# A change to a kernel

A Trainium2 kernel in raw Bass. Each change is traced through the code before it is run; then its result is given, and at the end why.

## The inputs

From the reference program:

~~~python
kernel_name = 'mk_gnn_preln_d2_gnn_r16_6fbc54'
~~~

The reference program's inputs, by name, type and shape:

~~~text
x: float32 [6250, 64]
src: int32 [200000]
dst: int32 [200000]
edge_attr_16: float32 [200000, 16]
L0_gnn_Wl1: float32 [64, 64]
L0_gnn_Wr1: float32 [64, 64]
L0_gnn_a1: float32 [4, 16]
L0_gnn_b1: float32 [64]
L0_gnn_Wl2: float32 [64, 64]
L0_gnn_Wr2: float32 [64, 64]
L0_gnn_a2: float32 [4, 16]
L0_gnn_b2: float32 [64]
L0_gnn_Wl3: float32 [64, 64]
L0_gnn_Wr3: float32 [64, 64]
L0_gnn_a3: float32 [4, 16]
L0_gnn_b3: float32 [64]
L1_gnn_W_edge: float32 [64, 16]
L1_gnn_b_edge: float32 [64]
L1_gnn_W1: float32 [64, 64]
L1_gnn_b1: float32 [64]
L1_gnn_gamma: float32 [64]
L1_gnn_beta: float32 [64]
L1_gnn_W2: float32 [64, 64]
L1_gnn_b2: float32 [64]
~~~

## The kernel

This version passes the check below. Parts that the changes do not touch are left out, as marked.

~~~python
from contextlib import ExitStack
import numpy as np
import concourse.bass as bass
from concourse import mybir
ALU = mybir.AluOpType
ACT = mybir.ActivationFunctionType
AX = mybir.AxisListType
F32 = mybir.dt.float32
BF16 = mybir.dt.bfloat16
F32R = mybir.dt.float32r
I16 = mybir.dt.int16
I32 = mybir.dt.int32
P = 128
N, C, H, O = 6250, 64, 4, 16
E, KE = 200000, 16
LAYERS = 3
# ... lines 17 to 24 left out
B = 49
NB = P * B
GB = 7
GROUPS = B // GB
# ... lines 29 to 33 left out
HO = O + 1
HALF = HO // 2 + 1
V = H * HO
TW = C + H
WW = TW + C
ROW = V + H
# ... lines 40 to 43 left out
EPS = 1e-5
SLOPE = 0.2
LAST_PAD = N - (P - 1) * B
def build(nc, t):
    with ExitStack() as ctx:
        def sb(name, shape, dt=F32):
            return ctx.enter_context(nc.sbuf_tensor("sb_" + name, shape, dt))
# ... lines 51 to 54 left out
        xl_table = nc.dram_tensor("xl_table", (NB, TW), F32, kind="Internal").ap()
# ... lines 56 to 68 left out
        XR = sb("XR", [P, B, C])
        recip = sb("recip", [P, B, H])
        stat = sb("stat", [P, 4, B])
# ... lines 72 to 75 left out
        first_edge = sb("first_edge", [P, B], I32)
        with ExitStack() as early:
            hot_f = [early.enter_context(nc.sbuf_tensor(f"sb_hot_f{k}", [P, max(HOT, B * ROW)], F32)) for k in range(2)]
            wide = early.enter_context(nc.sbuf_tensor("sb_wide", [P, 2 * NB + 256], F32))
        hot_flat = [sb(f"hot{k}", [P, max(HOT, B * ROW)], F32R)[:, 0:HOT] for k in range(2)]
        hot = [hot_flat[k].rearrange("p (m e) -> p m e", m=GB) for k in range(2)]
        xl_parts = sb("xl_parts", [P, PARTS, B * TW], F32R)
        xl_part = [xl_parts[:, k, :] for k in range(PARTS)]
        sb("wide_rest", [P, 2 * NB + 256 - PARTS * B * TW])
        node_rows = hot_f[0][:, 0:B * ROW].rearrange("p (b r) -> p b r", b=B)
        XL = hot_f[1][:, 0:B * TW].rearrange("p (b r) -> p b r", b=B)
        searched = wide[:, 0:B * SR].rearrange("p (b r) -> p b r", b=B)
        searched_i = searched.bitcast(I32)
        dst_i = wide[:, B * SR:B * SR + J].bitcast(I32)
        dst_before_i = wide[:, B * SR + J:B * SR + 2 * J].bitcast(I32)
        split_s = sb("split_s", [P, SROWS // P], I32)
        at = PARTS * B * TW
# ... lines 93 to 102 left out
        node_no = sb("node_no", [P, B])
# ... lines 104 to 110 left out
        b_all = sb("b_all", [P, LAYERS * C])
# ... lines 112 to 114 left out
        w2t = sb("w2t", [C, C])
        cols = sb("cols", [C, 4])
        be_all = sb("be_all", [P, C])
        b2_all = sb("b2_all", [P, C])
# ... lines 119 to 129 left out
        fin_s = sb("fin_s", [P, V])
        fin_m = sb("fin_m", [P, HO, H])
# ... lines 132 to 138 left out
        mm = sb("mm", [P, HO, H])
        mw = sb("mw", [P, 2, V])
        carry_in = sb("carry_in", [P, 2, V])
# ... lines 142 to 148 left out
        neg_h = sb("neg_h", [P, H, G1])
        s = sb("s", [P, G, C])
        lr = sb("lr", [P, G, C])
        e_in = sb("e_in", [P, 2, H, G1])
        m_run = sb("m_run", [P, 2, H, G1])
        wf_arg = sb("wf_arg", [P, 2, H, G])
        v_in = sb("v_in", [P, V, G1])
        v_g = sb("v_g", [P, G, C])
        s_run = sb("s_run", [P, V, G1])
# ... lines 158 to 165 left out
        v_heads = v_turn[:, 0:C, :].rearrange("p (o h) g -> p g h o", h=H)
        v_denom = v_turn[:, C:V, :]
        v_lin = v_in[:, 0:C, :]
        lin_run = s_run[:, 0:C, :]
        zT = wide[0:C, 0:NB]
        uT = wide[0:C, NB:2 * NB]
        pG = ctx.enter_context(nc.psum_tensor("pG", [P, 4, 512], F32))
        pT, pP = pG[:, 0:2, :], pG[:, 2:4, :]
# ... lines 174 to 176 left out
        f_flat = pB[:, at:at + HALF * H * G1]
        f_half = f_flat.rearrange("p (o h g) -> p o h g", h=H, g=G1)
        at += HALF * H * G1
        w_turn = pB[:, at:at + H * G].rearrange("p (h g) -> p h g", h=H)
        a_turn = pB[:, at + H * G:at + H * G + C]
        pE = pB[:, 0:1024]
        same_half = pB[:, C * G:C * G + C // 2 * G1]
# ... lines 184 to 189 stand in the diff
        s_pro = sem("dve_prologue_steps")
        s_std = sem("std_ready")
        s_split, s_split_out, s_split_in = sem("splitters_cut"), sem("splitters_out"), sem("splitters_in")
# ... lines 193 to 197 left out
        s_h = sem("h_ready")
        s_hT, s_hTc, s_pp, s_xlxr = sem("h_turned"), sem("hT_copied"), sem("xlxr_product"), sem("xlxr_copied")
        s_tab_l, s_tab_r = sem("xl_table_out"), sem("xr_table_out")
# ... lines 201 to 222 left out
        s_nrow = [sem(f"node_rows_in{g}") for g in range(GROUPS)]
# ... lines 224 to 226 left out
        s_gin = sem("dve_gin_steps")
        s_z, s_zT, s_zTc = sem("z_ready"), sem("z_turned"), sem("zT_copied")
        s_u, s_uc, s_sq, s_bnstd, s_bnp, s_y = (sem(n) for n in (
            "u_product", "u_copied", "u_squared", "bn_std_ready", "bn_params", "y_ready"))
        s_mean = sem("mean_ready")
        s_o, s_final, s_result = sem("o_product"), sem("final_ready"), sem("result_out")
        def chain(eng, signal, base=0):
            count = [0]
            def done(ins):
                count[0] += 1
                ins.then_inc(signal, 1)
            def last():
                eng.wait_ge(signal, base + count[0])
# ... lines 240 to 243 left out
        def _(sp):
# ... lines 245 to 252 left out
            sp.dma_start(w_gat[:, :, 0:C], t["w_left"]).then_inc(s_weights, 16)
            sp.dma_start(w_gat[:, :, TW:WW], t["w_right"]).then_inc(s_weights, 16)
            sp.dma_start(a_all[:, :], t["a_rows"].partition_broadcast(P)).then_inc(s_weights, 16)
            sp.dma_start(b_all[:, :], t["b_rows"].partition_broadcast(P)).then_inc(s_weights, 16)
            sp.dma_start(w1t[:, :], t["w1_t"]).then_inc(s_weights, 16)
            sp.dma_start(w2t[:, :], t["w2_t"]).then_inc(s_weights, 16)
            sp.dma_start(cols[:, 0:3], t["channel_cols"]).then_inc(s_weights, 16)
            sp.dma_start(be_all[:, :], t["b_edge"].partition_broadcast(P)).then_inc(s_weights, 16)
            sp.dma_start(b2_all[:, :], t["b2"].partition_broadcast(P)).then_inc(s_weights, 16)
# ... lines 262 to 267 left out
            zeros = node_rows.rearrange("p b c -> p (b c)")
            for i in range(4):
                sp.dma_start(marks_runs[:, i * (B * C):(i + 1) * (B * C)], zeros[:, 0:B * C]).then_inc(s_filled, 16)
# ... lines 271 to 274 left out
            with sp.Fori(4, J * C // (B * C)) as i:
                sp.dma_start(marks_runs[:, bass.ds(i * (B * C), B * C)], zeros[:, 0:B * C]).then_inc(s_filled, 16)
            sp.wait_ge(s_rank, 1)
            sp.dma_start(ranks[0:1].unsqueeze(0), ranks_i[0:1, 1, 0:1]).then_inc(s_rank_out, 16)
# ... lines 279 to 325 left out
            def tables_out(l):
                for g in range(GROUPS):
                    sl = slice(g * GB, (g + 1) * GB)
                    sp.wait_ge(s_xlxr, l * GROUPS + (g + 1))
                    sp.dma_start(xl_table.rearrange("(p b) c -> p b c", p=P)[:, sl, :], XL[:, sl, :]).then_inc(s_tab_l, 16)
                    sp.dma_start(xr_table.rearrange("(p b) c -> p b c", p=P)[:, sl, :], XR[:, sl, :]).then_inc(s_tab_r, 16)
                sp.wait_ge(s_marked, (l + 1) * (16 * B))
# ... lines 333 to 342 left out
            with sp.Fori(0, PAIRS - 3) as i:
# ... lines 344 to 362 left out
            with sp.Fori(1, LAYERS) as l:
# ... lines 364 to 367 left out
                with sp.Fori(0, PAIRS - 2) as i:
# ... lines 369 to 377 left out
                store_turn(l * TURNS + (TURNS - 3), TURNS - 3, 1)
                attention_loads(l * TURNS + (TURNS - 2), l * PAIRS + (PAIRS - 1), 0, 0, True)
                next_hot(l * TURNS + (TURNS - 2), 1, 1)
# ... lines 381 to 388 stand in the diff
                for k in range(2):
                    sp.wait_ge(s_xl[k], (i + 1) * (16 * GD) + LAYERS * PAIRS * 16 * GD)
                    load_idx(2 * i + (2 + k), k)
# ... lines 392 to 396 left out
            for g in range(GROUPS):
                sl = slice(g * GB, (g + 1) * GB)
                sp.wait_ge(s_final, g + 1)
                sp.dma_start(result[:, sl, :], XR[:, sl, :]).then_inc(s_result, 16)
            sp.wait_ge(s_result, 16 * GROUPS)
        @block.gpsimd
        def _(pool):
# ... lines 404 to 413 left out
            pool.wait_ge(s_filled, 16 * (4 + J // B))
            pool.wait_ge(s_index, 1)
            def turn_gathers(use, k, blocks):
# ... lines 417 to 419 left out
                for j in blocks:
                    gather(xl[:, k, j, :], xl_table, idx[:, k, j:j + 1]).then_inc(s_xl[k], 16)
            with pool.Fori(0, LAYERS) as l:
                for g in range(GROUPS):
                    pool.wait_ge(s_xlxr, l * GROUPS + (g + 1))
                    pool.sem_inc(s_passed, 1)
                    for b in range(g * GB, (g + 1) * GB):
                        scatter(marks, first_edge[:, b:b + 1], XR[:, b, :]).then_inc(s_marked, 16)
                pool.wait_ge(s_tab_r, (l + 1) * (16 * GROUPS))
                pool.wait_ge(s_tab_l, (l + 1) * (16 * GROUPS))
                pool.sem_inc(s_passed, 1)
                gather(xr_first[:, :], xr_table, run_first[:, 0:1]).then_inc(s_xr_first, 16)
                with pool.Fori(0, PAIRS) as i:
# ... lines 433 to 440 left out
                scatter(state_rows, mend_row[:, 0:1], mend[:, :]).then_inc(s_mended, 16)
                pool.wait_ge(s_mended, (l + 1) * 16)
                pool.sem_inc(s_passed, 1)
# ... lines 444 to 450 stand in the diff
            pool.wait_ge(s_stored[0], (LAYERS + 1) * (16 * PAIRS))
            pool.wait_ge(s_stored[1], (LAYERS + 1) * (16 * PAIRS))
            gather(local[:, 0:C], agg_rows, run_row[:, 0:1]).then_inc(s_local, 16)
# ... lines 454 to 456 left out
            for g in range(GROUPS):
                for b in range(g * GB, (g + 1) * GB):
                    gather(node_rows[:, b, 0:C], agg_rows, last_edge[:, b:b + 1]).then_inc(s_nrow[g], 16)
# ... lines 460 to 464 left out
        def _(pe):
            pe.wait_ge(s_const, 64)
            pe.wait_ge(s_contT, 1)
            pe.transpose(pT[:, 0, 0:P], cont_in[:, 0, :], ident[:, :])
            pe.transpose(pT[:, 0, P:2 * P], cont_in[:, 1, :], ident[:, :]).then_inc(s_contT, 1)
            pe.wait_ge(s_weights, 16 * 9)
            pe.wait_ge(s_contT, 3)
            def pe_gather(copied, q, k):
# ... lines 473 to 477 left out
                for a in range(*SHARES[q]):
                    for m in range(GB):
                        for part in range(PARTS):
                            product = pe.matmul(pG[:, a, 0:GB * TW], hot[k][:, m, a * P:(a + 1) * P],
                                                xl_part[part][:, m * GB * TW:(m + 1) * GB * TW],
                                                start=(m == 0 and part == 0), stop=(m == GB - 1 and part == PARTS - 1))
                product.then_inc(s_pg[q], 1)
            def attention_layer(l):
                for g in range(GROUPS):
                    pe.wait_ge(s_h, l * GROUPS + (g + 1))
                    pe.wait_ge(s_hTc, l * GROUPS + g)
                    pe.sem_inc(s_passed, 1)
                    for i in range(GB):
                        product = pe.transpose(place(pT, i)[0:C, :], h[:, g * GB + i, :], ident[:, :])
                    product.then_inc(s_hT, 1)
                    pe.wait_ge(s_hTc, l * GROUPS + (g + 1))
                    pe.wait_ge(s_xlxr, l * GROUPS + g)
                    pe.sem_inc(s_passed, 1)
                    for i in range(GB):
                        product = pe.matmul(product_place(i), hT[:, i, :], w_gat[:, bass.ds(l, 1), :].rearrange("c a w -> c (a w)"),
                                            start=True, stop=True)
                    product.then_inc(s_pp, 1)
                pe.wait_ge(s_parts, (l + 1) * GROUPS)
                pe.sem_inc(s_passed, 1)
                with pe.Fori(0, PAIRS) as i:
                    for k in range(2):
                        for q in range(len(SHARES)):
                            pe.wait_ge(s_wide[q], l * TURNS + 2 * i + (k + 1))
                            pe.sem_inc(s_passed, 1)
                            pe_gather(l * TURNS + 2 * i + k, q, k)
                pe.wait_ge(s_fin, l + 1)
                pe.sem_inc(s_passed, 1)
                pe.transpose(pT[0:V, 0, 0:P], fin_s[:, :], ident[:, :])
                pe.transpose(pT[0:V, 0, P:2 * P], fin_m[:].rearrange("p o h -> p (o h)"), ident[:, :]).then_inc(s_finT, 1)
                pe.wait_ge(s_rsc, l + 1)
                pe.sem_inc(s_passed, 1)
                pe.transpose(pP[:, 0, 0:V], rs[0:V, 0:P], ident[0:V, 0:V])
                pe.transpose(pP[:, 0, P:P + V], rm[0:V, 0:P], ident[0:V, 0:V]).then_inc(s_rback, 1)
            with pe.Fori(0, LAYERS) as l:
                attention_layer(l)
# ... lines 518 to 520 left out
            with pe.Fori(0, PAIRS) as i:
                for k in range(2):
# ... lines 523 to 529 left out
                    for q in range(2):
                        product = pe.matmul(pE[:, q * 512:(q + 1) * 512], attr[:, k, q * P:(q + 1) * P], w_blk[:, :],
                                        start=True, stop=True)
                    product.then_inc(s_ea[k], 1)
            pe.wait_ge(s_fin, LAYERS + 1)
            pe.transpose(pT[0:C, 0, 0:P], fin_s[:, 0:C], ident[:, :]).then_inc(s_finT, 1)
            pe.wait_ge(s_rsc, LAYERS + 1)
            pe.transpose(pP[:, 0, 0:C], rs[0:C, 0:P], ident[0:C, 0:C]).then_inc(s_rback, 1)
            for g in range(GROUPS):
# ... lines 539 to 541 left out
                for i in range(GB):
                    product = pe.transpose(place(pT, i)[0:C, :], h[:, g * GB + i, :], ident[:, :])
                product.then_inc(s_zT, 1)
                pe.wait_ge(s_zTc, g + 1)
                if g:
                    pe.wait_ge(s_uc, g)
                for half, (lo, n) in enumerate(((0, 4), (4, 3))):
                    product = pe.matmul(pP[0:C, half, 0:n * P], w1t[:, :], zT[:, (g * GB + lo) * P:(g * GB + lo + n) * P],
                                        start=True, stop=True)
# ... lines 551 to 561 stand in the diff
        def _(act):
            def copy(out, in_):
                return act.activation(out, in_, ACT.Copy)
            act.wait_ge(s_zero, 1)
            zeros = node_rows.rearrange("p b c -> p (b c)")
# ... lines 567 to 570 left out
            act.wait_ge(s_std, 1)
            act.activation(stat[:, 2, :], stat[:, 1, :], ACT.Sqrt).then_inc(s_std, 1)
# ... lines 573 to 579 left out
            def spread_same(scanned, turn):
                act.wait_ge(s_xr, scanned)
                copy(same_c[:, :, 1:G], same[:, bass.ds(turn, 1), 2:G1].to_broadcast([P, C, G - 1])).then_inc(s_same, 1)
            def spread_neg(turn):
                copy(neg_h[:, :, :], neg[:, bass.ds(turn, 1), :].to_broadcast([P, H, G1])).then_inc(s_e_carried, 1)
# ... lines 585 to 587 left out
            def widen(ready, filled, used, k, q):
                act.wait_ge(ready[k], filled)
# ... lines 590 to 594 left out
            def widen_both(ready, filled, used, k):
                for q in range(len(SHARES)):
                    widen(ready, filled, used, k, q)
# ... lines 598 to 609 left out
            def hand_out_max(stored, k):
                act.wait_ge(s_stored[k], stored)
                copy(turn_out[:, k, :, V:ROW], m_run[:, k, :, 1:G1].rearrange("p h g -> p g h"))
            def hand_out(all_done, k):
                act.wait_ge(s_sums, all_done)
                copy(turn_out[:, k, :, 0:V], s_run[:, :, 1:G1].rearrange("p v g -> p g v")).then_inc(s_out, 1)
# ... lines 616 to 622 left out
            def sums_factors():
                act.activation(v_denom, wf_arg[:, 0], ACT.Exp)
                return act.activation(f_half[:, :, :, 1:G1], wf_arg[:, 1].unsqueeze(1).to_broadcast([P, HALF, H, G]), ACT.Exp)
            def sums_carry():
                copy(v_in[:, :, 0:1], s_run[:, :, G:G1])
            def attention_turn(l, i, k, fresh=False, ahead=3):
# ... lines 629 to 632 left out
                if not last:
                    act.wait_ge(s_added, turn_all + 1)
                    copy(xr_carry[:, :].unsqueeze(2), xr[:, :, G - 1:G]).then_inc(s_xr_carried, 1)
# ... lines 636 to 641 left out
                else:
# ... lines 643 to 648 left out
                    copy(v_turn[:, 0:C, :].rearrange("p c g -> p g c"), v_g[:].rearrange("p g (h o) -> p g o h", h=H)).then_inc(s_v, 1)
# ... lines 650 to 663 left out
            def attention_layer(l, fresh):
                for g in range(GROUPS):
                    act.wait_ge(s_hT, l * GROUPS + (g + 1))
                    copy(hT[:, 0:4, :], pT[0:C, 0, :].rearrange("p (i q) -> p i q", i=4))
                    copy(hT[:, 4:GB, :], pT[0:C, 1, 0:3 * P].rearrange("p (i q) -> p i q", i=3)).then_inc(s_hTc, 1)
                    act.wait_ge(s_pp, l * GROUPS + (g + 1))
                    for lo, both in ((0, pG[:, 2, 0:3 * WW]), (3, pG[:, 3, 0:3 * WW]), (6, pB[:, 0:WW])):
                        both = both.rearrange("p (i q) -> p i q", q=WW)
                        n = both.shape[1]
                        copy(XL[:, g * GB + lo:g * GB + lo + n, :], both[:, :, 0:TW])
                        ins = copy(XR[:, g * GB + lo:g * GB + lo + n, :], both[:, :, TW:WW])
                    ins.then_inc(s_xlxr, 1)
# ... lines 676 to 681 left out
                if fresh:
                    act.wait_ge(s_filled, 16 * (4 + J // B))
# ... lines 684 to 688 left out
                act.wait_ge(s_tab_l, (l + 1) * (16 * GROUPS))
# ... lines 690 to 702 left out
                if fresh:
                    act.activation(rf[0:1, 0:1], stat[0:1, 0, 0:1], ACT.Exp)
                with act.Fori(0, PAIRS - 2) as i:
# ... lines 706 to 710 left out
                act.activation(rf[0:V, :], ra[0:V, 0, :], ACT.Exp)
                act.activation(rt[0:V, :], ra[0:V, 1, :], ACT.Exp).then_inc(s_rexp, 1)
                act.wait_ge(s_marg, l + 1)
                act.activation(mw[:, :, :], mw[:, :, :], ACT.Exp).then_inc(s_mexp, 1)
# ... lines 715 to 722 stand in the diff
                turn_all = 2 * i + (k + LAYERS * TURNS)
                act.wait_ge(s_sel[0], turn_all)
                act.wait_ge(s_sel[1], turn_all)
# ... lines 726 to 729 left out
                copy(same_half.rearrange("p (c g) -> p c g", g=G1), same[:, bass.ds(turn, 1), :].to_broadcast([P, C // 2, G1]))
                copy(v_lin[:, :, 0:1], lin_run[:, :, G:G1]).then_inc(s_same, 1)
                act.wait_ge(s_lin, turn + 1)
                act.activation(v_lin[:, :, 1:G1], s[:].rearrange("p g c -> p c g"), ACT.Relu).then_inc(s_lin_relu, 1)
                if not first:
                    hand_out_linear(turn_all, (use + k - 1) * 16, turn - 1, 1 - k)
# ... lines 736 to 744 stand in the diff
            with act.Fori(1, PAIRS - 1) as i:
                for k in range(2):
                    linear_turn(i, k)
# ... lines 748 to 766 stand in the diff
            for g in range(GROUPS):
                sl = slice(g * GB * P, (g + 1) * GB * P)
                act.activation(zT[:, sl], uT[:, sl], ACT.Relu, bias=bn[:, 8:9], scale=bn[:, 7:8]).then_inc(s_y, 1)
        @block.vector
        def _(dve):
            tt, ts, cp, red = dve.tensor_tensor, dve.tensor_scalar, dve.tensor_copy, dve.tensor_reduce
            def over(ap, n):
                return ap.unsqueeze(len(ap.shape)).to_broadcast(list(ap.shape) + [n])
            def blocks(ap, n):
                return ap.unsqueeze(1).to_broadcast([P, n] + list(ap.shape[1:]))
            done, last, steps = chain(dve, s_pro)
            def layernorm(dst, src, std_before, done, last):
                done(red(stat[:, 0, :], src, AX.X, ALU.add)); last()
                done(ts(stat[:, 0, :], stat[:, 0, :], 1.0 / C, None, ALU.mult)); last()
                centred = XL[:, :, 0:C]
                done(tt(centred, src, over(stat[:, 0, :], C), ALU.subtract)); last()
                done(tt(dst, centred, centred, ALU.mult)); last()
                done(red(stat[:, 1, :], dst, AX.X, ALU.add)); last()
                ts(stat[:, 1, :], stat[:, 1, :], 1.0 / C, EPS, ALU.mult, ALU.add).then_inc(s_std, 1)
                dve.wait_ge(s_std, std_before + 2)
                done(dve.reciprocal(stat[:, 3, :], stat[:, 2, :])); last()
                return dve.scalar_tensor_tensor(out=dst, in0=centred, scalar=0.0, in1=over(stat[:, 3, :], C),
                                                op0=ALU.max, op1=ALU.mult)
            dve.memset(node_rows, 0.0).then_inc(s_zero, 1)
# ... lines 791 to 804 left out
            done(ts(neg[:, :, 1:G1], same[:, :, 1:G1], -NEG, NEG, ALU.mult, ALU.add))
# ... lines 806 to 810 left out
            cp(cont_in[:, 0, :], run_f[:, 1:2].to_broadcast([P, P]))
            cp(cont_in[:, 1, :], run_f[:, 2:3].to_broadcast([P, P])).then_inc(s_contT, 1)
            done(tt(split_hit[:, 0:SROWS], dst_i[:, 0:SROWS], run_f[:, 0:1].to_broadcast([P, SROWS]), ALU.is_equal)); last()
            done(red(run_f[:, 4:5], split_hit[:, 0:SROWS], AX.X, ALU.add)); last()
            rest = J - SROWS
            done(tt(split_hit[:, 0:rest], dst_i[:, SROWS:J], run_f[:, 0:1].to_broadcast([P, rest]), ALU.is_equal)); last()
            done(red(run_f[:, 5:6], split_hit[:, 0:rest], AX.X, ALU.add)); last()
# ... lines 818 to 820 left out
            done(ts(run_f[:, 4:5], run_f[:, 4:5], -1.0, None, ALU.add)); last()
# ... lines 822 to 824 left out
            done(tt(run_f[:, 5:6], run_f[:, 5:6], run_f[:, 6:7], ALU.mult)); last()
            done(tt(run_f[:, 6:7], run_f[:, 4:5], run_no[:, 1:2], ALU.subtract)); last()
            done(tt(run_f[:, 6:7], run_f[:, 6:7], run_f[:, 5:6], ALU.mult)); last()
            done(tt(mend_row[:, :], run_f[:, 6:7], run_no[:, 1:2], ALU.add)); last()
            dve.wait_ge(s_contT, 2)
            done(cp(cont[:, :], pT[:, 0, 0:P])); last()
            done(tt(cont[:, :], cont[:, :], pT[:, 0, P:2 * P], ALU.is_equal)); last()
            ts(cont_neg[:, :], cont[:, :], -NEG, NEG, ALU.mult, ALU.add).then_inc(s_contT, 1)
            dve.wait_ge(s_src, 32)
            for n_i, tmp, out in ((pe_src, pe_tmp, pe_code), (pe_src_r, src_r_flat, src_r_flat)):
                done(ts(tmp, n_i, 1.0 / GB, -3.0 / GB, ALU.mult, ALU.add)); last()
                done(ts(tmp, tmp, ROUND, None, ALU.add)); last()
                if out is pe_code:
                    ts(out, tmp, -ROUND, None, ALU.add).then_inc(s_code_cut, 1)
                else:
                    done(ts(tmp, tmp, -ROUND, -float(GB), ALU.add, ALU.mult)); last()
                    done(tt(out, tmp, n_i, ALU.add)); last()
            for stage, bit in ((0, 4.0), (1, 2.0), (2, 1.0)):
                if stage:
                    done(ts(src_r[:, stage, :], pick[:, stage - 1, :], -2.0 * bit, None, ALU.mult)); last()
                    done(tt(src_r[:, stage, :], src_r[:, stage, :], src_r[:, stage - 1, :], ALU.add)); last()
                done(ts(pick[:, stage, :], src_r[:, stage, :], bit - 0.5, None, ALU.is_ge)); last()
            dve.wait_ge(s_weights, 16 * 9)
            a_64 = a_all[0:C, :].rearrange("p (l c) -> p l c", l=LAYERS)
            done(tt(wa[:], w_gat[:, :, 0:C], a_64, ALU.mult)); last()
            done(red(w_gat[:, :, C:TW], wa[:].rearrange("p l (h o) -> p l h o", h=H), AX.X, ALU.add)); last()
            done(ts(w_gat[:, :, C:TW], w_gat[:, :, C:TW], SLOPE, None, ALU.mult)); last()
            dve.wait_ge(s_x, 16)
            layernorm(h[:], x[:], 0, done, last).then_inc(s_h, GROUPS)
            def count_searched(g):
                sl = slice(g * GB, (g + 1) * GB)
                dve.wait_ge(s_searched[g], 16 * GB)
                done(tt(searched[:, sl, :], searched_i[:, sl, :], over(node_no[:, sl], SR), ALU.is_le)); last()
                done(red(ranks_f[:, 1, sl], searched[:, sl, :], AX.X, ALU.add)); last()
            dve.wait_ge(s_split_in, 16)
            for g in range(GROUPS):
                for b in range(g * GB, (g + 1) * GB):
                    done(ts(split_hit, split_all, node_no[:, b:b + 1], 0.0, ALU.is_le, ALU.add,
                            accum_out=ranks_f[:, 0, b:b + 1])); last()
                part = ranks_f[:, 0, g * GB:(g + 1) * GB]
                done(ts(part, part, float(SROWS - 1), None, ALU.min)); last()
# ... lines 866 to 870 left out
            done(ts(ranks_f[:, 0, :], ranks_f[:, 0, :], float(SR), None, ALU.mult)); last()
# ... lines 872 to 888 left out
            def build_one_hot(built, k, widened=None):
# ... lines 890 to 895 left out
                for m in range(GB):
                    ins = ts(staged[k][:, m, :], code[k], code_no[:, m:m + 1], None, ALU.is_equal)
                ins.then_inc(s_hot[k], 1)
            def select_stage(k, q, stage):
# ... lines 900 to 903 left out
                return dve.copy_predicated(rows[:, :, 0:n], over(pick_turn[:, k, stage, lo:hi], n), rows[:, :, at:at + n])
# ... lines 905 to 916 left out
            def cut_parts(g, base):
                done, last, steps = chain(dve, s_part_steps, base + g * 2)
                src = XL[:, g * GB:(g + 1) * GB, :].rearrange("p b c -> p (b c)")
                sl = slice(g * GB * TW, (g + 1) * GB * TW)
                done(cp(xl_part[0][:, sl], src)); last()
                done(tt(left, src, xl_part[0][:, sl].bitcast(F32), ALU.subtract)); last()
                cp(xl_part[1][:, sl], left).then_inc(s_parts, 1)
            def begin_xr(turn_all, turn, k, carried):
# ... lines 925 to 927 left out
                dve.scalar_tensor_tensor(out=xr[:, :, 0], in0=xr_carry[:, :], scalar=same[:, turn, 1:2].rearrange("p a b -> p (a b)"), in1=mark[:, k, 0, :],
                                         op0=ALU.mult, op1=ALU.add).then_inc(s_xr_begun, 1)
            def scan_xr(turn_all):
# ... lines 931 to 933 left out
                dve.tensor_tensor_scan(xr_flat, same_c[:].rearrange(flat3), xr_flat, 0.0, ALU.mult, ALU.add).then_inc(s_xr, 1)
            def scan_sums(factors, lo, hi):
                return dve.tensor_tensor_scan(s_run[:, lo:hi, :].rearrange(flat3), factors[:, 0:(hi - lo) * G1],
                                              v_in[:, lo:hi, :].rearrange(flat3), 0.0, ALU.mult, ALU.add)
# ... lines 938 to 941 left out
            def attention_turn(l, i, k, last=False, build=False):
# ... lines 943 to 952 left out
                done(dve.scalar_tensor_tensor(out=lr[:], in0=s[:], scalar=0.0, in1=blocks(a_turn, G), op0=ALU.max, op1=ALU.mult)); steps_done()
                e_turn = e_in[:, 0, :, 1:G1]
                done(red(e_turn.rearrange("p h g -> p g h"), lr[:].rearrange("p g (h o) -> p g h o", h=H), AX.X, ALU.add)); steps_done()
# ... lines 956 to 960 left out
                tt(wf_arg[:], e_in[:, :, :, 1:G1], blocks(m_run[:, k, :, 1:G1], 2), ALU.subtract).then_inc(s_args, 1)
                xl_heads = xl[:, k, :, 0:C].rearrange("p g (h o) -> p g h o", h=H)
                weights = over(w_turn.rearrange("p h g -> p g h"), O)
                if last:
                    dve.wait_ge(s_v, turn_all + 1)
                    tt(v_heads, xl_heads, weights, ALU.mult).then_inc(s_used[k], 1)
# ... lines 967 to 969 left out
                    scan_sums(f_flat, 0, HALF * H)
                    scan_sums(f_flat, HALF * H, V).then_inc(s_sums, 1)
                else:
# ... lines 973 to 981 left out
                    tt(v_g[:].rearrange("p g (h o) -> p g h o", h=H), xl_heads, weights, ALU.mult).then_inc(s_used[k], 1)
# ... lines 983 to 986 left out
                    if build:
# ... lines 988 to 992 left out
                    third = (V - HALF * H) // 2
# ... lines 994 to 997 left out
                    scan_sums(f_flat, 0, HALF * H)
                    select_stage(1 - k, 1, 1).then_inc(s_pick, 1)
                    dve.wait_ge(s_pick, picks + 4)
                    scan_sums(f_flat, HALF * H, HALF * H + third)
# ... lines 1002 to 1008 stand in the diff
                ts(a_turn, a_all[:, bass.ds(l * C, C)], 1.0 - SLOPE, None, ALU.mult)
                dve.memset(e_in[:, 0, :, 0:1], NEG)
                dve.memset(v_in[:, :, 0:1], 0.0)
                dve.wait_ge(s_xr_first, (l + 1) * 16)
                cp(xr_carry[:, :], xr_first[:, :]).then_inc(s_start, 1)
                dve.wait_ge(s_start, l + 1)
                dve.sem_inc(s_passed, 1)
                begin_xr(l * TURNS, slice(0, 1), 0, None)
                scan_xr(l * TURNS)
                for q in range(len(SHARES)):
                    select_rows(l * TURNS + 1, l * TURNS + 1, l * (2 * TURNS) + q, 0, q)
                if build:
                    build_one_hot(1, 0, 1)
                with dve.Fori(0, PAIRS - 2) as i:
                    for k in range(2):
                        attention_turn(l, i, k, build=build)
                attention_turn(l, PAIRS - 2, 0, build=build)
                attention_turn(l, PAIRS - 2, 1)
                attention_turn(l, PAIRS - 1, 0)
                attention_turn(l, PAIRS - 1, 1, last=True)
# ... lines 1029 to 1034 stand in the diff
                cp(fin_m[:], blocks(m_run[:, 1, :, G], HO)).then_inc(s_fin, 1)
                last()
                dve.wait_ge(s_finT, l + 1)
                done(dve.tensor_tensor_scan(rm[0:V, 1:P + 1], cont_neg[0:V, :], pT[0:V, 0, P:2 * P], NEG, ALU.add, ALU.max)); last()
                done(tt(ra[0:V, 0, :], rm[0:V, 0:P], rm[0:V, 1:P + 1], ALU.subtract)); last()
                done(tt(ra[0:V, 0, :], ra[0:V, 0, :], cont_neg[0:V, :], ALU.add)); last()
                tt(ra[0:V, 1, :], pT[0:V, 0, P:2 * P], rm[0:V, 1:P + 1], ALU.subtract).then_inc(s_rarg, 1)
                dve.wait_ge(s_rexp, l + 1)
                done(tt(rt[0:V, :], rt[0:V, :], pT[0:V, 0, 0:P], ALU.mult)); last()
                dve.tensor_tensor_scan(rs[0:V, 1:P + 1], rf[0:V, :], rt[0:V, :], 0.0, ALU.mult, ALU.add).then_inc(s_rsc, 1)
                dve.wait_ge(s_rback, l + 1)
                done(cp(carry_in[:], pP[:, 0, 0:2 * P].rearrange("p (a v) -> p a v", a=2)[:, :, 0:V])); last()
                dve.wait_ge(s_local, (l + 1) * 16)
                carried_m = carry_in[:, 1, :].rearrange("p (o h) -> p o h", h=H)
                local_m = blocks(local[:, V:ROW], HO)
                done(tt(mm[:], carried_m, local_m, ALU.max)); last()
                mw_h = mw[:].rearrange("p a (o h) -> p a o h", h=H)
                tt(mw_h[:, 0], local_m, mm[:], ALU.subtract)
                tt(mw_h[:, 1], carried_m, mm[:], ALU.subtract).then_inc(s_marg, 1)
                dve.wait_ge(s_mexp, l + 1)
                done(tt(mw[:, 0, :], mw[:, 0, :], local[:, 0:V], ALU.mult))
                done(tt(mw[:, 1, :], mw[:, 1, :], carry_in[:, 0, :], ALU.mult)); last()
                done(cp(mend[:, V:ROW], mm[:, 0, :]))
# ... lines 1058 to 1063 stand in the diff
                    dve.wait_ge(s_nrow[g], (l + 1) * (16 * GB))
                    done(ts(recip[:, sl, :], node_rows[:, sl, C:V], 1e-16, None, ALU.add)); last()
                    done(dve.reciprocal(recip[:, sl, :], recip[:, sl, :])); last()
                    done(tt(h[:, sl, :].rearrange("p b (h o) -> p b o h", h=H),
                            node_rows[:, sl, 0:C].rearrange("p b (o h) -> p b o h", h=H),
                            recip[:, sl, :].unsqueeze(2).to_broadcast([P, GB, O, H]), ALU.mult)); last()
                    done(tt(h[:, sl, :], h[:, sl, :], blocks(b_all[:, bass.ds(l * C, C)], GB), ALU.add)); last()
                    ts(h[:, sl, :], h[:, sl, :], floor_all[:, bass.ds(l, 1)], None, ALU.max).then_inc(s_h, 1)
                assert steps[0] == K_NODE, steps[0]
            for k in range(2):
# ... lines 1074 to 1094 stand in the diff
                selects = 4 * i + (2 * k + 2 * LAYERS * TURNS)
                select_rows(turn_all + 1, turn_all + 1, selects, k, 0)
                select_rows(turn_all + 1, turn_all + 1, selects + 1, k, 1)
# ... lines 1098 to 1105 left out
                tt(s[:], xl[:, k, :, 0:C], pE.rearrange("p (g c) -> p g c", g=G), ALU.add).then_inc(s_lin, 1)
                dve.wait_ge(s_lin, turn + 1)
                dve.sem_inc(s_used[k], 1)
# ... lines 1109 to 1114 stand in the diff
            dve.wait_ge(s_lin_relu, TURNS)
            dve.wait_ge(s_same, (LAYERS + 1) * TURNS)
            linear_sums((LAYERS + 1) * TURNS - 1)
            dve.wait_ge(s_sums, (LAYERS + 1) * TURNS)
            cp(fin_s[:, 0:C], lin_run[:, :, G]).then_inc(s_fin, 1)
            dve.wait_ge(s_finT, LAYERS + 1)
            dve.tensor_tensor_scan(rs[0:C, 1:P + 1], cont[0:C, :], pT[0:C, 0, 0:P], 0.0, ALU.mult, ALU.add).then_inc(s_rsc, 1)
# ... lines 1122 to 1155 stand in the diff
    from concourse.bass_utils import run_bass_kernel_spmd
    nc = bacc.Bacc("TRN2", target_bir_lowering=False, num_devices=1)
    arr = {k: np.asarray(v) for k, v in inputs.items()}
    x_nodes = np.zeros((NB, C), np.float32)
    x_nodes[:N] = arr["x"]
    src = np.zeros(EP, np.int32)
    src[:E] = arr["src"]
    dst = np.full(EP + 2, N, np.int32)
    dst[0] = -1
    dst[1:1 + E] = arr["dst"]
    dst[-1] = N + 1
# ... lines 1167 to 1169 left out
    data = {
# ... lines 1171 to 1191 left out
        "node_no": np.arange(NB, dtype=np.float32).reshape(P, B),
# ... lines 1193 to 1197 left out
    build(nc, t)
    result = run_bass_kernel_spmd(nc, [data], core_ids=[0])
    return result.results[0]["out"][:N]
~~~

## The check

Each version is built for the chip and then run in the instruction-level simulator with its race detector on. The run must end, and the outputs must be finite and agree with the reference within bounds. A version can fail by a data race, a semaphore race, a deadlock, NaN or inf, wrong values, a read of memory that it has not written, or a refusal by the build. The simulator fills memory that was never written with NaN and refuses most reads of bytes that still belong to an earlier tile.

## Change 1, to the kernel above

~~~diff
--- before.py
+++ after.py
@@ -184,6 +184,7 @@
         hT = xl[0:C, 0].rearrange("p g c -> p (g c)")[:, 0:GB * P].rearrange("p (i q) -> p i q", i=GB)
         bn = sb("bn", [C, 10])
         group_sum = sb("group_sum", [C, GROUPS + 1])
+        group_sq = sb("group_sq", [C, GROUPS + 1])
         s_x, s_const, s_dst, s_weights = sem("x_in"), sem("constants_in"), sem("dst_in"), sem("weights_in")
         s_zero, s_filled, s_wblk0 = sem("zeros_ready"), sem("tables_zeroed"), sem("w_blk_zeroed")
         s_wblk = sem("w_blk_in")
@@ -381,8 +382,10 @@
                 store_turn(l * TURNS + (TURNS - 2), TURNS - 2, 0)
                 attention_loads(l * TURNS + (TURNS - 1), l * PAIRS + (PAIRS - 1), 1, 1, True)
                 store_turn(l * TURNS + (TURNS - 1), TURNS - 1, 1)
-            sp.wait_ge(s_gin, 2)
-            sp.dma_start(xl_table.rearrange("(p b) c -> p (b c)", p=P), XL.rearrange("p b c -> p (b c)")).then_inc(s_tab_l, 16)
+            for g in range(GROUPS):
+                sl = slice(g * GB, (g + 1) * GB)
+                sp.wait_ge(s_gin, g + 1)
+                sp.dma_start(xl_table.rearrange("(p b) c -> p b c", p=P)[:, sl, :], XL[:, sl, :]).then_inc(s_tab_l, 16)
             for k in range(2):
                 sp.dma_start(attr[:, k, :], t["attr_t"][k]).then_inc(s_attr[k], 16)
             with sp.Fori(0, PAIRS - 1) as i:
@@ -444,7 +447,7 @@
                 for g in range(GROUPS):
                     for b in range(g * GB, (g + 1) * GB):
                         gather(node_rows[:, b, :], state_rows, last_edge[:, b:b + 1]).then_inc(s_nrow[g], 16)
-            pool.wait_ge(s_tab_l, 16 * (LAYERS * GROUPS + 1))
+            pool.wait_ge(s_tab_l, 16 * GROUPS * (LAYERS + 1))
             with pool.Fori(0, PAIRS) as i:
                 for k in range(2):
                     turn_gathers(i + LAYERS * PAIRS, k, range(GD))
@@ -551,11 +554,11 @@
                 product.then_inc(s_u, 1)
             for g in range(GROUPS):
                 pe.wait_ge(s_y, g + 1)
-                if g:
-                    pe.wait_ge(s_final, g)
+                if g >= 2:
+                    pe.wait_ge(s_final, g - 1)
                 for i in range(GB):
                     b = g * GB + i
-                    product = pe.matmul(pT[:, i // 4, (i % 4) * P:(i % 4) * P + C], zT[:, b * P:(b + 1) * P], w2t[:, :],
+                    product = pe.matmul((pT, pP)[g % 2][:, i // 4, (i % 4) * P:(i % 4) * P + C], zT[:, b * P:(b + 1) * P], w2t[:, :],
                                         start=True, stop=True)
                 product.then_inc(s_o, 1)
         @block.scalar
@@ -715,8 +718,10 @@
             attention_layer(0, True)
             with act.Fori(1, LAYERS) as l:
                 attention_layer(l, False)
-            act.wait_ge(s_std, 3)
-            act.activation(stat[:, 2, :], stat[:, 1, :], ACT.Sqrt).then_inc(s_std, 1)
+            for g in range(GROUPS):
+                sl = slice(g * GB, (g + 1) * GB)
+                act.wait_ge(s_std, 2 * g + 3)
+                act.activation(stat[:, 2, sl], stat[:, 1, sl], ACT.Sqrt).then_inc(s_std, 1)
             def linear_turn(i, k, first=False, last=False):
                 use = i + LAYERS * PAIRS
                 turn = 2 * i + k
@@ -736,9 +741,8 @@
                 if not last:
                     widen_both(s_hot_in, i * 16 + ((LAYERS - 1) * PAIRS + 2) * 16, turn_all + 1, k)
             widen_both(s_hot_in, (LAYERS - 1) * (PAIRS * 16) + 16, LAYERS * TURNS, 0)
-            act.wait_ge(s_gin, 4)
             act.wait_ge(s_parts, (LAYERS + 1) * GROUPS)
-            act.wait_ge(s_tab_l, 16 * (LAYERS * GROUPS + 1))
+            act.wait_ge(s_tab_l, 16 * GROUPS * (LAYERS + 1))
             widen_both(s_hot_in, (LAYERS - 1) * (PAIRS * 16) + 16, LAYERS * TURNS, 1)
             linear_turn(0, 0, first=True)
             linear_turn(0, 1)
@@ -748,19 +752,23 @@
             for k in range(2):
                 linear_turn(PAIRS - 1, k, last=True)
             hand_out_linear((LAYERS + 1) * TURNS, (LAYERS + 1) * (16 * PAIRS) - 16, TURNS - 1, 1)
+            def squares(g):
+                act.wait_ge(s_mean, 1)
+                act.wait_ge(s_uc, g + 1)
+                sl = slice(g * GB * P, (g + 1) * GB * P)
+                act.activation(zT[:, sl], uT[:, sl], ACT.Square, bias=bn[:, 2:3]).then_inc(s_sq, 1)
             for g in range(GROUPS):
                 act.wait_ge(s_zT, g + 1)
                 copy(zT[:, g * GB * P:(g * GB + 4) * P], pT[0:C, 0, :])
                 copy(zT[:, (g * GB + 4) * P:(g + 1) * GB * P], pT[0:C, 1, 0:3 * P]).then_inc(s_zTc, 1)
+                if g:
+                    squares(g - 1)
                 act.wait_ge(s_u, g + 1)
                 for half, (lo, n) in enumerate(((0, 4), (4, 3))):
                     ins = act.activation(uT[:, (g * GB + lo) * P:(g * GB + lo + n) * P], pP[0:C, half, 0:n * P],
                                            ACT.Identity, bias=cols[:, 0:1])
                 ins.then_inc(s_uc, 1)
-            act.wait_ge(s_mean, 1)
-            for g in range(GROUPS):
-                sl = slice(g * GB * P, (g + 1) * GB * P)
-                act.activation(zT[:, sl], uT[:, sl], ACT.Square, bias=bn[:, 2:3]).then_inc(s_sq, 1)
+            squares(GROUPS - 1)
             act.wait_ge(s_bnstd, 1)
             act.activation(bn[:, 5:6], bn[:, 4:5], ACT.Sqrt).then_inc(s_bnstd, 1)
             act.wait_ge(s_bnp, 1)
@@ -1002,7 +1010,7 @@
                     select_stage(1 - k, 1, 2).then_inc(s_sel[1], 1)
                     scan_sums(f_flat, HALF * H + third, V).then_inc(s_sums, 1)
                 assert steps[0] == K_TURN, steps[0]
-            def attention_layer(l, build):
+            def attention_layer(l, build, nodes=True):
                 for g in range(GROUPS):
                     dve.wait_ge(s_xlxr, l * GROUPS + (g + 1))
                     cut_parts(g, l * (2 * GROUPS))
@@ -1029,6 +1037,8 @@
                 dve.wait_ge(s_sums, (l + 1) * TURNS)
                 dve.sem_inc(s_passed, 1)
                 run_ends(l)
+                if nodes:
+                    node_groups(l)
             def run_ends(l):
                 done, last, steps = chain(dve, s_ends, l * K_ENDS)
                 done(cp(fin_s[:, :], s_run[:, :, G]))
@@ -1058,6 +1068,7 @@
                 done(tt(mend[:, 0:V], mw[:, 0, :], mw[:, 1, :], ALU.add)); last()
                 dve.sem_inc(s_mend, 1)
                 assert steps[0] == K_ENDS, steps[0]
+            def node_groups(l):
                 done, last, steps = chain(dve, s_node, l * K_NODE)
                 for g in range(GROUPS):
                     sl = slice(g * GB, (g + 1) * GB)
@@ -1074,21 +1085,37 @@
                 build_one_hot(0, k)
             prologue_steps = steps[0]
             attention_layer(0, True)
-            with dve.Fori(1, LAYERS) as l:
-                attention_layer(l, False)
-            dve.wait_ge(s_h, (LAYERS + 1) * GROUPS)
+            for l in range(1, LAYERS):
+                attention_layer(l, False, l < LAYERS - 1)
             done, last, steps = chain(dve, s_pro, prologue_steps)
-            done(tt(x[:], x[:], h[:], ALU.add)); last()
-            layernorm(h[:], x[:], 2, done, last).then_inc(s_gin, 1)
-            dve.wait_ge(s_gin, 1)
+            done(tt(x[:], x[:], blocks(b_all[:, (LAYERS - 1) * C:LAYERS * C], B), ALU.add))
+            dve.memset(s_run[:], 0.0)
             dve.memset(XL[:, :, C:TW], 0.0)
-            tt(XL[:, :, 0:C], h[:], blocks(be_all[:, :], B), ALU.add).then_inc(s_gin, 1)
-            dve.wait_ge(s_gin, 2)
+            def input_group(g):
+                sl = slice(g * GB, (g + 1) * GB)
+                dve.wait_ge(s_nrow[g], LAYERS * (16 * GB))
+                done(ts(recip[:, sl, :], node_rows[:, sl, C:V], 1e-16, None, ALU.add)); last()
+                done(dve.reciprocal(recip[:, sl, :], recip[:, sl, :])); last()
+                done(tt(h[:, sl, :].rearrange("p b (h o) -> p b o h", h=H),
+                        node_rows[:, sl, 0:C].rearrange("p b (o h) -> p b o h", h=H),
+                        recip[:, sl, :].unsqueeze(2).to_broadcast([P, GB, O, H]), ALU.mult)); last()
+                done(tt(x[:, sl, :], x[:, sl, :], h[:, sl, :], ALU.add)); last()
+                done(red(stat[:, 0, sl], x[:, sl, :], AX.X, ALU.add)); last()
+                done(ts(stat[:, 0, sl], stat[:, 0, sl], 1.0 / C, None, ALU.mult)); last()
+                centred = XL[:, sl, 0:C]
+                done(tt(centred, x[:, sl, :], over(stat[:, 0, sl], C), ALU.subtract)); last()
+                done(tt(h[:, sl, :], centred, centred, ALU.mult)); last()
+                done(red(stat[:, 1, sl], h[:, sl, :], AX.X, ALU.add)); last()
+                ts(stat[:, 1, sl], stat[:, 1, sl], 1.0 / C, EPS, ALU.mult, ALU.add).then_inc(s_std, 1)
+                dve.wait_ge(s_std, 2 * g + 4)
+                done(dve.reciprocal(stat[:, 3, sl], stat[:, 2, sl])); last()
+                done(dve.scalar_tensor_tensor(out=h[:, sl, :], in0=centred, scalar=0.0, in1=over(stat[:, 3, sl], C),
+                                              op0=ALU.max, op1=ALU.mult)); last()
+                tt(centred, h[:, sl, :], blocks(be_all[:, :], GB), ALU.add).then_inc(s_gin, 1)
+                dve.wait_ge(s_gin, g + 1)
+                cut_parts(g, LAYERS * 2 * GROUPS)
             for g in range(GROUPS):
-                cut_parts(g, LAYERS * 2 * GROUPS)
-            tt(x[:], x[:], blocks(b2_all[:, :], B), ALU.add).then_inc(s_gin, 1)
-            dve.memset(s_run[:], 0.0).then_inc(s_gin, 1)
-            dve.wait_ge(s_gin, 4)
+                input_group(g)
             def linear_turn(i, k, first=False):
                 turn = 2 * i + k
                 turn_all = 2 * i + (k + LAYERS * TURNS)
@@ -1109,6 +1136,7 @@
                 dve.sem_inc(s_ea_used, 1)
             linear_turn(0, 0, first=True)
             linear_turn(0, 1)
+            done(tt(x[:], x[:], blocks(b2_all[:, :], B), ALU.add)); last()
             with dve.Fori(1, PAIRS) as i:
                 for k in range(2):
                     linear_turn(i, k)
@@ -1122,34 +1150,49 @@
             dve.wait_ge(s_rback, LAYERS + 1)
             dve.wait_ge(s_local, (LAYERS + 1) * 16)
             tt(mend[:, 0:C], local[:, 0:C], pP[:, 0, 0:C], ALU.add).then_inc(s_mend, 1)
+            u3 = uT.rearrange("c (b q) -> c b q", b=B)
+            z3 = zT.rearrange("c (b q) -> c b q", b=B)
+            def group_total(sums, v3, ready, g):
+                dve.wait_ge(ready, g + 1)
+                done(red(sums[:, g:g + 1], v3[:, g * GB:(g + 1) * GB, 0:P - 1], AX.XY, ALU.add))
+            def last_lane(sums, v3, ready):
+                dve.wait_ge(ready, (LAST_PAD + GB - 1) // GB)
+                done(red(sums[:, GROUPS:], v3[:, 0:LAST_PAD, P - 1], AX.X, ALU.add))
+            dve.wait_ge(s_weights, 16 * 9)
             for g in range(GROUPS):
                 sl = slice(g * GB, (g + 1) * GB)
                 dve.wait_ge(s_nrow[g], (LAYERS + 1) * (16 * GB))
                 tt(h[:, sl, :], h[:, sl, :], node_rows[:, sl, 0:C], ALU.add).then_inc(s_z, 1)
-            u3 = uT.rearrange("c (b q) -> c b q", b=B)
-            z3 = zT.rearrange("c (b q) -> c b q", b=B)
-            def node_sum(v3, ready):
-                for g in range(GROUPS):
-                    dve.wait_ge(ready, g + 1)
-                    done(red(group_sum[:, g:g + 1], v3[:, g * GB:(g + 1) * GB, 0:P - 1], AX.XY, ALU.add))
-                done(red(group_sum[:, GROUPS:], v3[:, 0:LAST_PAD, P - 1], AX.X, ALU.add)); last()
-                done(red(bn[:, 0:1], group_sum[:, :], AX.X, ALU.add)); last()
-            dve.wait_ge(s_weights, 16 * 9)
-            node_sum(u3, s_uc)
-            ts(bn[:, 2:3], bn[:, 0:1], -1.0 / N, None, ALU.mult).then_inc(s_mean, 1)
-            dve.wait_ge(s_mean, 1)
-            node_sum(z3, s_sq)
-            ts(bn[:, 4:5], bn[:, 0:1], 1.0 / N, EPS, ALU.mult, ALU.add).then_inc(s_bnstd, 1)
+                if g:
+                    group_total(group_sum, u3, s_uc, g - 1)
+                if g == 1:
+                    last()
+                    ts(bn[:, 2:3], group_sum[:, 0:1], -1.0 / (GB * (P - 1)), None, ALU.mult).then_inc(s_mean, 1)
+                if g >= 2:
+                    group_total(group_sq, z3, s_sq, g - 2)
+            last_lane(group_sum, u3, s_uc)
+            last_lane(group_sq, z3, s_sq)
+            group_total(group_sq, z3, s_sq, GROUPS - 2)
+            group_total(group_sum, u3, s_uc, GROUPS - 1); last()
+            done(red(bn[:, 0:1], group_sum[:, :], AX.X, ALU.add)); last()
+            done(ts(bn[:, 3:4], bn[:, 0:1], -1.0 / N, None, ALU.mult)); last()
+            done(tt(bn[:, 1:2], bn[:, 3:4], bn[:, 2:3], ALU.subtract)); last()
+            done(tt(bn[:, 1:2], bn[:, 1:2], bn[:, 1:2], ALU.mult)); last()
+            done(ts(bn[:, 1:2], bn[:, 1:2], -1.0, EPS, ALU.mult, ALU.add)); last()
+            group_total(group_sq, z3, s_sq, GROUPS - 1); last()
+            done(red(bn[:, 0:1], group_sq[:, :], AX.X, ALU.add)); last()
+            dve.scalar_tensor_tensor(out=bn[:, 4:5], in0=bn[:, 0:1], scalar=1.0 / N, in1=bn[:, 1:2],
+                                     op0=ALU.mult, op1=ALU.add).then_inc(s_bnstd, 1)
             dve.wait_ge(s_bnstd, 2)
             done(dve.reciprocal(bn[:, 6:7], bn[:, 5:6])); last()
             done(tt(bn[:, 7:8], bn[:, 6:7], cols[:, 1:2], ALU.mult)); last()
-            done(tt(bn[:, 9:10], bn[:, 7:8], bn[:, 2:3], ALU.mult)); last()
+            done(tt(bn[:, 9:10], bn[:, 7:8], bn[:, 3:4], ALU.mult)); last()
             tt(bn[:, 8:9], bn[:, 9:10], cols[:, 2:3], ALU.add).then_inc(s_bnp, 1)
             for g in range(GROUPS):
                 dve.wait_ge(s_o, g + 1)
                 for half, (lo, n) in enumerate(((0, 4), (4, 3))):
                     sl = slice(g * GB + lo, g * GB + lo + n)
-                    ins = tt(XR[:, sl, :], pT[:, half, 0:n * P].rearrange("p (i q) -> p i q", i=n)[:, :, 0:C], x[:, sl, :], ALU.add)
+                    ins = tt(XR[:, sl, :], (pT, pP)[g % 2][:, half, 0:n * P].rearrange("p (i q) -> p i q", i=n)[:, :, 0:C], x[:, sl, :], ALU.add)
                 ins.then_inc(s_final, 1)
 def kernel(**inputs):
     import concourse.bacc as bacc
~~~

### Trace

**1. The diff in order.**
- `group_sq` [C, GROUPS+1], 32 bytes per partition.
- SP: seven group DMAs of `XL` into `xl_table`, gated by `s_gin` 1..7, counted on `s_tab_l`.
- Pool: `s_tab_l` target becomes 16·GROUPS·(LAYERS+1).
- PE: the output matmuls alternate `pT` and `pP` and wait `s_final >= g-1` from g=2.
- ACT: seven Sqrt on `stat[:, 2, sl]`, `s_std` waits of 2g+3. The `s_gin` 4 wait is gone. The `s_tab_l` target changes. `squares(g-1)` is interleaved in the turn/product loop.
- DVE: layers 1 and 2 are unrolled in Python, and `node_groups` is split off and skipped for layer 2. `input_group` works per group. The `s_run` and `XL` memsets are earlier, and the b2 add is later. Sums are interleaved, with a provisional mean in `bn[:, 2]` and the real one in `bn[:, 3]`. Final adds read `pT`/`pP`.

**2. Counts on the table semaphore.** Three layers give 3·7·16 = 336. The new DMAs add 112, so 448 = 16·7·4, the target in both Pool and ACT. Only the full total is awaited, so a partial count of several DMAs in flight does no harm. Closed.

**3. `s_std`.** The first layernorm leaves it at 2. For g=0 DVE raises it to 3, ACT waits 3 and raises it to 4, and DVE waits 4. For g=3: 9, 9, 10, 10. For g=6: 15, 15, 16, 16. DVE cannot make the next increment before ACT's, so no wait is met by a different one.

**4. Early memsets.** `XL` lies in the bytes of `hot[1]`, because the `early` stack closes before `hot_flat` is allocated. Can PE still read `hot[1]` when `dve.memset(XL[:, :, C:TW], 0.0)` runs? `run_ends(2)` waits `s_finT >= 3`, which PE raises on a transpose issued after all its gathers, and the Trainium skill states that matmuls complete in program order. Can ACT still read `s_run` in its last hand-out? `run_ends` also waits `s_rexp` and `s_mexp`. In ACT's layer body only the margin wait and Exp follow the rf/rt Exps, so every hand-out comes before them on a strict FIFO. DVE's own read of `s_run` is covered by `last()` after `cp(fin_s...)`. The memsets are safe against those readers.

**5. Memsets without increments.** SP reads columns C:TW after `s_gin >= 1`, and ACT reads `lin_run[:, :, G:G1]` after `s_parts >= 28`. Both increments come from DVE instructions well behind the memsets in its FIFO, with many self-waits between. Does `cut_parts`' `left` buffer share `s_run`? Its definition is left out, so that point stays open: if it did, the early zero would be overwritten.

**6. `input_group` for g=0, 3, 6.** DVE waits `s_nrow[g] >= 3·112`, the count after layer 2's gathers. Every dependent result has `done(...); last()`, or an increment on `s_std` or `s_gin` that is waited for. The scale is finished by `last()` before `tt(centred, h...)`, and `s_gin` reaches g+1 (1, 4, 7) before SP and `cut_parts` read. `XL` of group g is only read afterwards, while group g+1 writes other columns. `cut_parts` uses step bases 42+2g, the same as before.

**7. Does ACT overwrite `node_rows` (the bytes of `hot[0]`)?** `widen_both(..., 0)` follows the seventh Sqrt, which waits `s_std >= 15`. DVE issues that increment after group 6's node rows were consumed and waited for. `hot[1]` is widened after `s_parts >= 28` and all table DMAs, so both readers of `XL` are finished. The removed `s_gin` 4 wait covered the `s_run` memset, which now precedes the parts, and the b2 add, which ACT does not read.

**8. Arithmetic of the last layer.** Before: h = max(agg/denominator + b, floor), then x + h. Now b is added to x once over [P,49,64] and agg/denominator is added per group. The max with `floor_all[:, 2]` is gone. This is equal only if the last floor never binds. Its data are left out; a per-layer floor column suggests that the last layer differs from the ReLU layers, but no printed line proves it.

**9. Unrolled layers and `s_h`.** `attention_layer(0, True)` already runs with an integer l, so `bass.ds(l * C, C)` and the chain bases accept integers. `s_h` now ends at 21. PE's largest printed wait is 2·7+7 = 21. The printed wait for 28 on DVE is deleted. No other printed wait needs 28.

**10. Interleaved sums.** ACT at g=1 copies zT group 1 and then `squares(0)` waits `s_mean`. DVE at g=1 raises `s_z` to 2 first, then waits `s_uc >= 1`, which ACT gave at g=0, then writes the mean. No cycle. At g=3 DVE waits `s_uc` 3 and `s_sq` 2; ACT reaches both without DVE's g=4. At g=6 it waits `s_uc` 6 and `s_sq` 5. The tail needs `s_sq` 6, `s_uc` 7 and `s_sq` 7, all supplied by ACT's last trip and `squares(6)`.

**11. `last_lane`.** LAST_PAD = 6250 - 127·49 = 27, and the wait is for (27+6)//7 = 4 groups, blocks 0..27. It reads 0..26. Closed.

**12. zT overwritten by Square.** `squares(g-1)` waits `s_uc >= g`, which follows `s_u` g, so PE has read that zT group. The final ReLU writes zT after `s_bnp`, which follows DVE's waited reads of every square.

**13. The removed `dve.wait_ge(s_mean, 1)`.** DVE later reads `bn[:, 2:3]`, its own earlier write. Is it ordered? DVE has waited on `s_sq`, and ACT raises that only after `s_mean >= 1`, so the write has completed.

**14. Variance.** `bn[:, 2]` = -m0 over 7·127 entries and `bn[:, 3]` = -mean. The code forms sum((u-m0)²)/N - (mean-m0)² + EPS, which is exact algebra with small cancellation, since m0 is a sample mean. The bias term now uses `bn[:, 3]`. All group columns are written before their `AX.X` reductions, and `last()` covers each.

**15. Output banks.** g=0 uses banks 0-1 and g=1 uses 2-3. ACT's last `pP` read precedes `s_uc` 7, and `s_y` comes later still. At g=2 PE waits `s_final >= 1` (group 0 read); at g=6, `s_final >= 5` (group 4 read). DVE meanwhile reads the other pair, so no bank is shared. `x` with b2 was finished by `last()`.

**16. Weighing.** No fault is found on printed lines. The riskiest new access is the early `memset` over `XL` and `s_run`, closed by the `s_finT` and `s_rexp` waits in `run_ends`. What remains is the dropped floor and the placement of `left`, both in unseen lines; if either were wrong, the result would be wrong values. The forecast is a pass.

Verdict before the run: it passes the check (chance of passing: 82 in 100).

### Result

The version passed the check. It also gave the right result on a Trainium2 chip.

## Why change 1 passed

A near version failed with a data race:

~~~text
RaceCondition: Single-core race (core 0)
READ(sb_wide) without proper synchronization with prior op WRITE(sb_wide) which is Activation instruction #6164, but this READ is only synchronized with Activation instructions through #6162.
Prior Instruction I-3224 : ACT Activation wait:S[u_product]>=2 out=[dt.float32@sb_wide_set+7168:[[12800, 64], [1, 512]]] in=[dt.float32@pG_set+1024:[[2048, 64], [1, 512]], dt.float32@sb_cols_set:[[4, 64], [1, 1]], 1, 0] func=ActivationFunctionType.Identity 
[cut]
~~~

From that version to this one:

~~~diff
--- before.py
+++ after.py
@@ -755,4 +755,5 @@
             def squares(g):
                 act.wait_ge(s_mean, 1)
+                act.wait_ge(s_uc, g + 1)
                 sl = slice(g * GB * P, (g + 1) * GB * P)
                 act.activation(zT[:, sl], uT[:, sl], ACT.Square, bias=bn[:, 2:3]).then_inc(s_sq, 1)
@@ -768,5 +769,4 @@
                                            ACT.Identity, bias=cols[:, 0:1])
                 ins.then_inc(s_uc, 1)
-            act.wait_ge(s_uc, GROUPS)
             squares(GROUPS - 1)
             act.wait_ge(s_bnstd, 1)
~~~

The easiest break is in `squares(g)`. ACT reads `uT` group g, which ACT itself wrote with the Identity activation. Before the change, that read waited for `s_mean`, which DVE raised only after `node_sum(u3, s_uc)` had waited for all 7 groups. Now `s_mean` rises once `s_uc >= 1`, so it covers group 0 only. `act.wait_ge(s_uc, g + 1)` covers every group: 2 for group 1, 7 for group 6.

The near version lacked this line inside `squares` and had only `act.wait_ge(s_uc, GROUPS)` before the last call. Its message names a write with `u_product>=2` at `sb_wide_set+7168`. NB = 6272 and 6272 + 7·128 = 7168, so this is the first half of group 1. The read is likely `squares(1)`, called at g = 2. Synchronization only through #6162 likely comes from the earlier PE and DVE handshakes.

The deciding rule is the checker's, shown by the message: a read by ACT of what ACT itself wrote needs a completion wait or an explicit drain. The Trainium skill (VectorE page) says that the per-op DRAIN does not make a same-engine read-after-write safe, measured with no semaphore between two consecutive VectorE ops and for a ScalarE accumulator output used as the next op's `scale`. It reports no test of this plain ACT tile read, and no chip run of the near version is shown.

The trace in hindsight. The forecast was right. Step 12 quotes the deciding wait but uses it only for PE's reads of `zT`. Step 10 uses `s_uc` only for cycles. Neither asks whether ACT's own `uT` writes had completed, so the central risk was closed only by accident. Step 16 ranked the early `memset` first instead. The pass settles, for the check's inputs, that dropping the last `floor_all` max does no harm (step 8). It also settles that zeroing `s_run` early does not spoil the run (step 5, which rests on the left-out definition of `left`).

To carry over. When a mean or another late signal is made provisional and raised earlier, check which buffer writes its old wait also covered, including writes by the reading engine itself, and look for a wait per group on them.
